# A change to a kernel

A Trainium2 kernel in raw Bass. Each change is traced through the code before it is run; then its result is given, and at the end why.

## The inputs

From the reference program:

~~~python
kernel_name = 'mk_xattn_seq_d2_seqx_r4_5b1a90'
~~~

The reference program's inputs, by name, type and shape:

~~~text
x: float32 [4, 1024, 320]
ctx_768: float32 [4, 64, 192]
L0_xattn_Wq: float32 [320, 320]
L0_xattn_Wk: float32 [192, 320]
L0_xattn_Wv: float32 [192, 320]
L0_xattn_Wo: float32 [320, 320]
L0_xattn_bo: float32 [320]
L1_xattn_Wq: float32 [320, 320]
L1_xattn_Wk: float32 [192, 320]
L1_xattn_Wv: float32 [192, 320]
L1_xattn_Wq_ca: float32 [4, 320]
L1_xattn_Wk_ca: float32 [192, 320]
L1_xattn_Wv_ca: float32 [192, 320]
L1_xattn_Wout: float32 [320, 320]
L1_xattn_b_out: float32 [320]
~~~

## The kernel

This version passes the check below. Parts that the changes do not touch are left out, as marked.

~~~python
from contextlib import ExitStack
import concourse.bass as bass
from concourse import mybir
F32 = mybir.dt.float32
F32R = mybir.dt.float32r
ALU = mybir.AluOpType
ACT = mybir.ActivationFunctionType
AX = mybir.AxisListType
B, S, F, C, NK = 4, 1024, 320, 192, 64
P = 128
HALF = 512
H0, D0 = 20, 16
H1, D1 = 8, 40
T = 4
K1 = NK - T
PAIRS0, PAIRS1 = H0 // 2, H1 // 2
GROUP = 4
QT = HALF // P
KT = S // P
# ... lines 20 to 22 left out
HC = H1 * C
PC = 2 * C
HT = H1 * T
CH = C // 2 + 1
# ... lines 27 to 29 left out
COMBOS = [(0, 0), (0, 1), (1, 1), (1, 2), (2, 3)]
FT = [P, P, F - 2 * P]
QS0_ROWS = 3 * 32 + H0
SLOTS = 4
class Ring:
# ... lines 35 to 40 left out
    def bank(self, *name):
        return self.banks[self.at[name] % len(self.banks)]
# ... lines 43 to 47 left out
    def wait_full(self, eng, b, *name):
        i = self.at[name]
        eng.wait_ge(self.full[i % len(self.banks)], b * self.per + (i // len(self.banks) + 1))
    def read(self, ins, *name):
        ins.then_inc(self.free[self.at[name] % len(self.banks)], 1)
    def wait_read(self, eng, b, *name):
        i = self.at[name]
        eng.wait_ge(self.free[i % len(self.banks)], b * self.per + (i // len(self.banks) + 2))
    def wait_before(self, eng, b, s, *name):
        if s:
            self.wait_read(eng, b, *name)
        else:
            eng.wait_ge(self.free[(len(self.names) - 1) % len(self.banks)], b * self.per + 1)
# ... lines 61 to 72 left out
def ring1_order():
    for s in range(2):
        yield from (("q", s, t) for t in range(3))
# ... lines 76 to 93 stand in the diff
            return ctx.enter_context(nc.sbuf_tensor(name, shape, dt))
        def sem(name):
            return ctx.enter_context(nc.semaphore(name))
# ... lines 97 to 99 left out
        CAS = sb("pCAS", [96, HC], F32R)
# ... lines 101 to 103 left out
        KB0H, KB0L = sb("pKB0H", [P, 3, 8, NK], F32R), sb("pKB0L", [P, 3, 8, NK], F32R)
        KB1H, KB1L = sb("pKB1H", [P, 3, 3, NK], F32R), sb("pKB1L", [P, 3, 3, NK], F32R)
        V0, V1 = sb("pV0", [P, F]), sb("pV1", [P, len(COMBOS), P])
# ... lines 107 to 110 left out
        bank = [ctx.enter_context(nc.psum_tensor(f"pbank{i}", [P, HALF], F32)) for i in range(4)]
        loaded, filled, read = sem("pro_loaded"), sem("pro_filled"), sem("pro_read")
        own, const_ready, zeroed = sem("pro_dve_done"), sem("pro_const_ready"), sem("pro_zeroed")
        weights_hi = sem("pro_weights_hi")
        stored, blocks_out = sem("pro_stored"), sem("pro_blocks_out")
# ... lines 116 to 119 left out
        def _(sp):
# ... lines 121 to 123 left out
            for b in range(B):
                sp.dma_start(scr["KS1"][b], zero1[:]).then_inc(stored, 16)
            sp.wait_ge(const_ready, 2)
            for b in range(B):
                sp.dma_start(scr["KS0"][b, 96:96 + H0], onesr0[:].bitcast(F32)).then_inc(stored, 16)
            sp.wait_ge(stored, 16 * 2 * B)
            for b in range(B):
# ... lines 131 to 137 stand in the diff
                        sp.dma_start(scr["KS0"][b, 32 * seg:32 * seg + 32, p, :],
                                     src[32 * j:32 * j + 32, t, 2 * j:2 * j + 2, :].bitcast(F32)
                                     .rearrange("p a k -> p (a k)")).then_inc(blocks_out, 16)
                sp.dma_start(scr["KB1"][b], KB1H[:].bitcast(F32)).then_inc(blocks_out, 16)
                for seg, src in enumerate((KB1H, KB1H, KB1L)):
                    for h in range(H1):
                        t, j = h // 3, h % 3
                        sp.dma_start(scr["KS1"][b, D1 * seg:D1 * seg + D1, h // 2, h % 2,
                                                NK * (h % 2):NK * (h % 2) + NK],
                                     src[D1 * j:D1 * j + D1, t, j, :].bitcast(F32)).then_inc(blocks_out, 16)
                sp.dma_start(scr["V0"][b], V0[:]).then_inc(blocks_out, 16)
# ... lines 149 to 156 left out
        def _(pool):
            nc.gpsimd.memset(zero1[:], 0.0).then_inc(zeroed, 1)
        @block.scalar
        def _(act):
# ... lines 161 to 165 left out
        def _(pe):
# ... lines 167 to 262 left out
def layers(nc, a, scr, w, out):
    with ExitStack() as ctx:
        def sb(name, shape, dt=F32):
            return ctx.enter_context(nc.sbuf_tensor(name, shape, dt))
        def sem(name):
            return ctx.enter_context(nc.semaphore(name))
        bank = [ctx.enter_context(nc.psum_tensor(f"bank{i}", [P, HALF], F32)) for i in range(8)]
        R0 = Ring(ring0_order(), bank[0:3], [sem(f"l0_bank{i}_full") for i in range(3)],
                  [sem(f"l0_bank{i}_read") for i in range(3)])
        R1 = Ring(ring1_order(), bank[4:7], [sem(f"l1_bank{i}_full") for i in range(3)],
                  [sem(f"l1_bank{i}_read") for i in range(3)])
        sums0, sums1 = bank[3], bank[7]
        WqH, WqL, WoH, WoL, W1H, W1L, W2H, W2L, EX = (
            w[k] for k in ("Wq0H", "Wq0L", "Wo0H", "Wo0L", "W1H", "W1L", "W2H", "W2L", "EX"))
        bo0, bo1 = sb("bo0_sb", [P, 3]), sb("bo1_sb", [P, 3])
# ... lines 278 to 284 stand in the diff
        KS1 = sb("KS1_sb", [P, PAIRS1, 2, P], F32R)
        V1 = sb("V1_sb", [P, len(COMBOS), P])
# ... lines 287 to 292 stand in the diff
        QS0 = sb("QS0", [QS0_ROWS, 2 * GROUP, HALF], F32R)
        nmax0 = sb("nmax0", [P, QT, H0])
        nmaxT0 = sb("nmaxT0", [H0, HALF], F32R)
        P0 = sb("P0", [P, SLOTS, HALF])
        rec0 = sb("rec0", [P, P])
        x1T = sb("x1T", [P, 3, S])
        X1H, X1L = sb("X1H", [P, 3, HALF], F32R), sb("X1L", [P, 3, HALF], F32R)
        q1H, q1L = sb("q1H", [P, 3, HALF], F32R), sb("q1L", [P, 3, HALF])
# ... lines 301 to 306 left out
        GS = sb("GS", [97, S], F32R)
        X1N = sb("X1N", [P, KT, H1, D1 + 1])
        cmax2, cmax = sb("cmax2", [P, HC // P, 2]), sb("cmax", [P, HC // P])
        cmaxT = sb("cmaxT", [HC // P, P], F32R)
        PCA = P1
# ... lines 312 to 318 stand in the diff
        P3S = X1H
        const_here, const_set = sem("const_here"), sem("const_set")
        pack0_here, pack1_here, x_here = sem("pack0_here"), sem("pack1_here"), [sem(f"x_here{s}") for s in range(2)]
# ... lines 322 to 327 stand in the diff
        o1_hi, o1_lo = sem("o1_hi"), sem("o1_lo")
        cmax_ready, cas_here, pca_used = sem("cmax_ready"), sem("cas_here"), sem("pca_used")
        dve_ca, act_ca, out_done = sem("dve_ca"), sem("act_ca"), sem("out_done")
# ... lines 331 to 336 left out
        ACT_CA = PAIRS1 + 2 + 1
        with nc.Block() as first:
# ... lines 339 to 351 stand in the diff
                sp.dma_start(dst[:], a[k]).then_inc(const_here, 16)
            def load_queries0(b, s, t):
                if t == 2:
                    R0.wait_read(sp, b, "sT", s, GROUP - 1)
                else:
                    R0.wait_read(sp, b, "q", s, t)
                for p in pairs_of(t):
                    j = p - GROUP * t
                    for seg, src in enumerate((q0H, q0L, q0H)):
                        sp.dma_start(QS0[32 * seg:32 * seg + 32, GROUP * (t % 2) + j].bitcast(F32),
                                     src[32 * j:32 * j + 32, t].bitcast(F32)).then_inc(qs0_here[t], 16)
            def load_maxima0(t):
                n, g = len(pairs_of(t)), GROUP * (t % 2)
                sp.dma_start(QS0[96:96 + H0, g:g + n].bitcast(F32),
                             nmaxT0[:].bitcast(F32).unsqueeze(1).to_broadcast([H0, n, HALF])).then_inc(qs0_here[t], 16)
            def load_queries1(b, s, p):
                if p >= 2:
                    R1.wait_read(sp, b, "sT", s, p - 2)
                for i in range(2):
                    t, j = (2 * p + i) // 3, (2 * p + i) % 3
                    for seg, src in enumerate((q1H, q1L, q1H)):
                        sp.dma_start(QS1[D1 * seg:D1 * seg + D1, p % 2, i].bitcast(F32),
                                     src[D1 * j:D1 * j + D1, t].bitcast(F32)).then_inc(qs1_here[p], 16)
# ... lines 375 to 414 stand in the diff
            nc.gpsimd.memset(GS[96:97].bitcast(F32), 1.0).then_inc(const_set, 1)
            pool.wait_ge(const_set, 1)
            nc.gpsimd.memset(X1N[:], 1.0).then_inc(const_set, 1)
# ... lines 418 to 452 stand in the diff
                u = b * 2 + s
                for t in range(3):
                    act.wait_ge(sums0_done, u * 4 + t + 1)
                    for p in pairs_of(t):
                        R0.wait_full(act, b, "sT", s, p)
                        R0.read(nc.scalar.activation(P0[:, p % SLOTS], R0.bank("sT", s, p)[:], ACT.Exp, scale=SCALE0),
# ... lines 459 to 472 stand in the diff
                    act.wait_ge(qs1_here[p], u * (16 * QG1) + 1)
                act.wait_ge(gs_here, u * 48 + 1)
                for t in range(3):
                    R1.wait_full(act, b, "q", s, t)
                    nc.scalar.copy(q1H[0:MQ1[t], t], R1.bank("q", s, t)[0:MQ1[t]]).then_inc(q1_hi, 1)
                for qt in range(QT):
                    R1.wait_full(act, b, "xn", s, qt)
# ... lines 480 to 504 stand in the diff
                        R1.wait_full(act, b, "csT", p, kt)
                        R1.read(nc.scalar.activation(PCA[:, n % SLOTS, 0:PC], R1.bank("csT", p, kt)[:, 0:PC], ACT.Exp,
                                                     scale=SCALE1), "csT", p, kt)
# ... lines 508 to 513 stand in the diff
                    nc.scalar.copy(hsT[:, c, 0:2], bk[:, 0:2]).then_inc(act_ca, 1)
# ... lines 515 to 543 stand in the diff
                        for t in range(2):
                            qt = 2 * qp + i
                            R0.wait_full(dve, b, "max", s, qt, t)
# ... lines 547 to 555 left out
            def normalize0(b, s):
# ... lines 557 to 560 left out
                for c in range(QT):
# ... lines 562 to 568 left out
                    ins = nc.vector.tensor_tensor(o, o, rec.rearrange("p (t c) -> p t c", t=3), ALU.mult)
# ... lines 570 to 573 left out
                for t in range(3):
                    dve.wait_ge(o0_hi, u * 3 + (t + 1))
# ... lines 576 to 586 stand in the diff
                    .then_inc(x1_lo, 1)
                nc.vector.tensor_tensor(X1H[64:P, 2], x1T[64:P, 2, half(s)], X1H[64:P, 2].bitcast(F32), ALU.subtract)\
                    .then_inc(x1_lo, 1)
                for t in range(3):
                    dve.wait_ge(q1_hi, u * 3 + (t + 1))
# ... lines 592 to 604 stand in the diff
                R1.wait_read(dve, b, "pv", s, 2)
                r = ROWS1[0]
                for c in range(QT):
# ... lines 608 to 614 left out
                    ins = nc.vector.tensor_tensor(o, o, rec.rearrange("p (t c) -> p t c", t=3), ALU.mult)
# ... lines 616 to 619 left out
                for t in range(3):
                    r = ROWS1[t]
# ... lines 622 to 634 stand in the diff
                        R1.read(nc.vector.tensor_reduce(cmax2[:, m, s:s + 1], R1.bank("cmax", m, s)[:], axis=AX.X,
# ... lines 636 to 641 stand in the diff
                    done[0] += 1
                    dve.wait_ge(dve_ca, b * DVE_CA + done[0])
# ... lines 644 to 659 left out
                pf = p3[:].rearrange("p c h t -> p c (h t)")
                link(nc.vector.tensor_copy(P3[:, :, 0], pf))
# ... lines 662 to 681 stand in the diff
            pe.wait_ge(const_set, 3)
            def products(ring, b, name, rows, parts, cols=HALF):
                ring.wait_free(pe, b, *name)
                for i, (lhsT, rhs) in enumerate(parts):
                    last = nc.tensor.matmul(ring.bank(*name)[0:rows, 0:cols], lhsT, rhs, start=(i == 0),
                                            stop=(i == len(parts) - 1))
                ring.filled(last, *name)
# ... lines 689 to 699 stand in the diff
                    for i in range(2):
# ... lines 701 to 713 stand in the diff
                for qt in range(QT):
                    last = nc.tensor.transpose(R0.bank("maxT", s)[0:H0, P * qt:P * qt + P], nmax0[:, qt], ident[:])
                R0.filled(last, "maxT", s)
            def attend0(b, s):
                u = b * 2 + s
                pe.wait_ge(sums0_read, u * 2 + 1)
                for t in range(3):
                    pe.wait_ge(qs0_here[t], u * (16 * QG0[t]) + 16 * QG0[t] + 1)
                    for p in pairs_of(t):
                        products(R0, b, ("sT", s, p), P, [(KS0[:, p], QS0[:, GROUP * (t % 2) + p - GROUP * t])])
                    for p in pairs_of(t):
                        R0.wait_read(pe, b, "sT", s, p)
                    R0.wait_free(pe, b, "pv", s, t)
                    for j in range(GROUP):
                        p = GROUP * t + j % len(pairs_of(t))
                        last = nc.tensor.matmul(R0.bank("pv", s, t)[32 * j:32 * j + 32], V0[:, 32 * p:32 * p + 32],
                                                P0[:, p % SLOTS], start=True, stop=True)
                    R0.filled(last, "pv", s, t)
                    for p in pairs_of(t):
                        for c in range(QT):
                            last = nc.tensor.matmul(sums0[32 * c:32 * c + 32, 0:P], OH0[:, p],
# ... lines 735 to 741 stand in the diff
                    if c < QT - 1:
                        R0.wait_free(pe, b, "rec", s, c)
                        dst = R0.bank("rec", s, c)[:, 0:3 * P]
                    else:
                        dst = sums0[:, P:4 * P]
                    for t in range(3):
                        last = nc.tensor.matmul(dst[:, P * t:P * t + P], E0[32 * c:32 * c + H0, P * t:P * t + P],
                                                rec0[32 * c:32 * c + H0], start=True, stop=True)
                    if c < QT - 1:
# ... lines 751 to 760 stand in the diff
                    products(R1, b, ("q", s, t), MQ1[t],
                             split_parts(W1H, W1L, X1H, X1L, slice(120 * t, 120 * t + MQ1[t])))
                for qt in range(QT):
                    R1.wait_free(pe, b, "xn", s, qt)
                    for t in range(3):
                        r = FT[t]
# ... lines 767 to 772 stand in the diff
                    R1.wait_free(pe, b, "max", s, qt)
# ... lines 774 to 781 left out
                R1.wait_free(pe, b, "maxT", s)
# ... lines 783 to 793 stand in the diff
                    r = ROWS1[t]
                    products(R1, b, ("pv", s, t), r, [(V1[:, i, 0:r], P1[:, p]) for i, (tt, p) in enumerate(COMBOS)
                                                      if tt == t])
                pe.wait_ge(sums1_read, b * USES1 + 2 * s + 1)
                for p in range(PAIRS1):
                    for c in range(QT):
# ... lines 800 to 805 stand in the diff
                    if c < QT - 1:
                        R1.wait_free(pe, b, "rec", s, c)
                        dst = R1.bank("rec", s, c)[0:r, 0:3 * P]
                    else:
                        dst = sums1[0:r, P:4 * P]
# ... lines 811 to 813 left out
                    if c < QT - 1:
# ... lines 815 to 834 stand in the diff
                    if kt == 0:
                        pe.wait_ge(sums1_read, b * USES1 + (4 + p) + 1)
                    R1.wait_read(pe, b, "csT", p, kt)
                    for i in range(2):
                        last = nc.tensor.matmul(sums1[64 * i:64 * i + D1 + 1, 0:C], X1N[:, kt, 2 * p + i],
# ... lines 840 to 852 stand in the diff
                    for p in range(PAIRS1):
                        last = nc.tensor.transpose(R1.bank("cnat", c)[0:CH, P * p:P * p + P],
# ... lines 855 to 866 left out
                for c in range(2):
                    R1.wait_read(pe, b, "cnT", c)
                    for t in range(3):
                        r = FT[t]
# ... lines 871 to 894 stand in the diff
        w = {}
        for k, n in (("Wq0", F), ("Wo0", 3 * P), ("W1", 368), ("W2", F)):
            for part in "HL":
                w[k + part] = ctx.enter_context(nc.sbuf_tensor(f"{k}{part}", [P, 3, n], F32R))
# ... lines 899 to 912 left out
def shape_constants():
# ... lines 914 to 916 left out
    part = np.arange(P)
# ... lines 918 to 990 left out
    wo = host(L0_xattn_Wo)
# ... lines 992 to 1017 left out
~~~

## The check

Each version is built for the chip and then run in the instruction-level simulator with its race detector on. The run must end, and the outputs must be finite and agree with the reference within bounds. A version can fail by a data race, a semaphore race, a deadlock, NaN or inf, wrong values, a read of memory that it has not written, or a refusal by the build. The simulator fills memory that was never written with NaN and refuses most reads of bytes that still belong to an earlier tile.

## Change 1, to the kernel above

~~~diff
--- before.py
+++ after.py
@@ -76,18 +76,27 @@
         yield from (("xn", s, qt) for qt in range(QT))
         yield from (("max", s, qt) for qt in range(QT))
         yield ("maxT", s)
+        if s == 1:
+            yield from (("cmax", m, i) for m in range(HC // P) for i in range(2))
+            yield ("cmaxT",)
         yield from (("sT", s, p) for p in range(PAIRS1))
         yield from (("pv", s, t) for t in range(3))
         yield from (("rec", s, t) for t in range(3))
         yield from (("wo", s, t) for t in range(3))
-    yield from (("cmax", m, s) for m in range(HC // P) for s in range(2))
-    yield ("cmaxT",)
     yield from (("csT", p, kt) for p in range(PAIRS1) for kt in range(KT))
     yield from (("cnat", c) for c in range(2))
     yield from (("cnT", c) for c in range(2))
     yield ("cs3",)
     yield from (("cexp", s) for s in range(2))
     yield from (("fin", s, t) for s in range(2) for t in range(3))
+LAYER0 = [("load0", 0)] + [(k, s) for s in range(2)
+                           for k in ("project0", "maxima0", "attend0", "normalize0", "output0")]
+BOTH = [("handover", 0), ("load0", 0), ("project1", 0), ("project0", 0), ("maxima1", 0), ("maxima0", 0),
+        ("scores1", 0), ("attend0", 0), ("values1", 0), ("normalize0", 0), ("normalize1", 0), ("output0", 0),
+        ("output1", 0), ("project1", 1), ("project0", 1), ("maxima1", 1), ("channel_maxima", 0), ("maxima0", 1),
+        ("scores1", 1), ("channel_shift", 0), ("attend0", 1), ("values1", 1), ("normalize0", 1), ("normalize1", 1),
+        ("output0", 1), ("output1", 1), ("channel_values", 0), ("channel_values", 1), ("tokens", 0),
+        ("spread", 0), ("final", 0), ("final", 1)]
 def prologue(nc, a, scr, w):
     with ExitStack() as ctx:
         def sb(name, shape, dt=F32):
@@ -131,7 +140,7 @@
                 sp.dma_start(scr["KS1"][b, 3 * D1:P], onesr1[:].bitcast(F32)).then_inc(stored, 16)
             for b in range(B):
                 sp.wait_ge(read, 15 + 3 * (b + 1))
-                sp.dma_start(scr["KB0"][b], KB0H[:].bitcast(F32)).then_inc(blocks_out, 16)
+                sp.dma_start(scr["KB0"][b], KB0H[:].bitcast(F32).rearrange("p t h k -> p (t h) k")[:, 0:H0]).then_inc(blocks_out, 16)
                 for seg, src in enumerate((KB0H, KB0H, KB0L)):
                     for p in range(PAIRS0):
                         t, j = p // GROUP, p % GROUP
@@ -278,7 +287,7 @@
         ident = sb("ident_sb", [P, P])
         OH0, OH1 = sb("OH0_sb", [P, PAIRS0, 32]), sb("OH1_sb", [P, PAIRS1, 32])
         E0, E1 = sb("E0_sb", [P, 3 * P]), sb("E1_sb", [P, 3 * P])
-        KB0 = sb("KB0_sb", [P, 3, 8, NK], F32R)
+        KB0 = sb("KB0_sb", [P, H0, NK], F32R)
         KS0 = sb("KS0_sb", [QS0_ROWS, PAIRS0, P], F32R)
         V0 = sb("V0_sb", [P, F])
         KB1 = sb("KB1_sb", [P, 3, 3, NK], F32R)
@@ -287,6 +296,7 @@
         A3 = sb("A3_sb", [P, 3, HT])
         VW = sb("VW_sb", [96, F], F32R)
         CAS = sb("CAS_sb", [97, HC], F32R)
+        X = sb("X_sb", [P, 3, S])
         XH, XL = sb("XH", [P, 3, HALF], F32R), sb("XL", [P, 2, HALF], F32R)
         q0H, q0L = sb("q0H", [P, 3, HALF], F32R), sb("q0L", [P, 3, HALF])
         o0 = q0L
@@ -312,7 +322,7 @@
         CO = sb("CO", [P, PAIRS1, C])
         crec = sb("crec", [CH, 2, H1])
         hs = sb("hs", [CH, 2, H1, D1])
-        hsT = sb("hsT", [P, 2, 3, CH])
+        hsT = q1L[:, 0:2, 0:3 * CH].rearrange("p c (t n) -> p c t n", t=3)
         m3, s3, r3 = sb("m3", [CH, 2, H1]), sb("s3", [CH, 2, H1]), sb("r3", [CH, 2, H1])
         d3, e3, p3 = sb("d3", [CH, 2, H1, T]), sb("e3", [CH, 2, H1, T]), sb("p3", [CH, 2, H1, T])
         P3 = sb("P3", [CH, 2, 3, HT], F32R)
@@ -322,6 +332,7 @@
         x_hi, x_lo, q0_hi = sem("x_hi"), sem("x_lo"), sem("q0_hi")
         qs0_here = [sem(f"qs0_here{t}") for t in range(3)]
         sums0_done, sums0_read, o0_hi, o0_lo = sem("sums0_done"), sem("sums0_read"), sem("o0_hi"), sem("o0_lo")
+        x1_here = sem("x1_here")
         x1_hi, x1_lo, q1_hi = sem("x1_hi"), sem("x1_lo"), sem("q1_hi")
         gs_here, qs1_here = sem("gs_here"), [sem(f"qs1_here{i}") for i in range(PAIRS1)]
         sums1_done, sums1_read = sem("sums1_done"), sem("sums1_read")
@@ -339,13 +350,29 @@
             @first.sync
             def _(sp):
                 for x in R0.free + R1.free + qs0_here + qs1_here + [gs_here, sums0_read, sums0_done, sums1_read,
-                                                                    pca_used, out_done]:
+                                                                    pca_used, out_done, x1_here]:
                     sp.sem_inc(x, 1)
         block = ctx.enter_context(nc.Block())
+        def pairs_of_part(part):
+            return range(2 * part, 2 * part + 2)
         def pairs_of(t):
             return range(GROUP * t, min(GROUP * t + GROUP, PAIRS0))
         def half(s):
             return slice(s * HALF, (s + 1) * HALF)
+        def scratch(k, b):
+            return scr[k][bass.ds(b, 1)].squeeze(0)
+        def run(eng, steps):
+            def go(name, b, s):
+                if name in steps:
+                    steps[name](b, s)
+            for name, s in LAYER0:
+                go(name, 0, s)
+            with eng.Fori(0, B - 1) as b:
+                for name, s in BOTH:
+                    go(name, b + 1 if name.endswith("0") else b, s)
+            for name, s in BOTH:
+                if not name.endswith("0"):
+                    go(name, B - 1, s)
         @block.sync
         def _(sp):
             for dst, k in consts:
@@ -375,40 +402,48 @@
             def load_maxima1(p):
                 sp.dma_start(QS1[3 * D1:P, p % 2].bitcast(F32),
                              nmaxT1[:].bitcast(F32).unsqueeze(1).to_broadcast([H1, 2, HALF])).then_inc(qs1_here[p], 16)
-            with sp.Fori(0, B) as b:
-                for s in range(2):
-                    load_queries0(b, s, 0)
-                    load_queries0(b, s, 1)
-                    R0.wait_read(sp, b, "maxT", s)
-                    load_maxima0(0)
-                    load_maxima0(1)
-                    load_queries0(b, s, 2)
-                    load_maxima0(2)
+            def project0(b, s):
+                load_queries0(b, s, 0)
+                load_queries0(b, s, 1)
+            def maxima0(b, s):
+                R0.wait_read(sp, b, "maxT", s)
+                load_maxima0(0)
+                load_maxima0(1)
+            def attend0(b, s):
+                load_queries0(b, s, 2)
+                load_maxima0(2)
+            def handover(b, _):
                 R1.wait_before(sp, b, 0)
                 for dst, k in ((KB1, "KB1"), (KS1, "KS1"), (V1, "V1"), (A3, "A3"), (VW, "VW")):
                     d = dst[:] if k in ("V1", "A3") else dst[:].bitcast(F32)
-                    sp.dma_start(d, scr[k][bass.ds(b, 1)].squeeze(0)).then_inc(pack1_here, 16)
-                sp.dma_start(CAS[0:96].bitcast(F32), scr["CAS"][bass.ds(b, 1)].squeeze(0)).then_inc(pack1_here, 16)
-                for s in range(2):
-                    R1.wait_read(sp, b, "q", s, 2)
-                    for seg, src in enumerate((q1H, q1L, q1H)):
-                        sp.dma_start(GS[HT * seg:HT * seg + HT, half(s)].bitcast(F32),
-                                     src[96:P, 2].bitcast(F32)).then_inc(gs_here, 16)
-                    load_queries1(b, s, 0)
-                    load_queries1(b, s, 1)
-                    R1.wait_read(sp, b, "maxT", s)
-                    load_maxima1(0)
-                    load_maxima1(1)
-                    for p in range(2, PAIRS1):
-                        load_queries1(b, s, p)
-                        load_maxima1(p)
+                    sp.dma_start(d, scratch(k, b)).then_inc(pack1_here, 16)
+                sp.dma_start(CAS[0:96].bitcast(F32), scratch("CAS", b)).then_inc(pack1_here, 16)
+            def project1(b, s):
+                R1.wait_read(sp, b, "q", s, 2)
+                for seg, src in enumerate((q1H, q1L, q1H)):
+                    sp.dma_start(GS[HT * seg:HT * seg + HT, half(s)].bitcast(F32),
+                                 src[96:P, 2].bitcast(F32)).then_inc(gs_here, 16)
+                load_queries1(b, s, 0)
+                load_queries1(b, s, 1)
+            def maxima1(b, s):
+                R1.wait_read(sp, b, "maxT", s)
+                load_maxima1(0)
+                load_maxima1(1)
+            def scores1(b, s):
+                for p in range(2, PAIRS1):
+                    load_queries1(b, s, p)
+                    load_maxima1(p)
+            def channel_shift(b, _):
                 R1.wait_read(sp, b, "cmaxT")
                 sp.dma_start(CAS[96:97].bitcast(F32), cmaxT[:].bitcast(F32)).then_inc(cas_here, 16)
-                for s in range(2):
-                    R1.wait_read(sp, b, "fin", s, 2)
-                    cols = bass.ds(b * S + s * HALF, HALF)
-                    sp.dma_start(out[:, 0:2, cols], x1T[:, 0:2, half(s)]).then_inc(out_done, 16)
-                    sp.dma_start(out[0:FT[2], 2, cols], x1T[0:FT[2], 2, half(s)]).then_inc(out_done, 16)
+            def final(b, s):
+                R1.wait_read(sp, b, "fin", s, 2)
+                cols = bass.ds(b * S + s * HALF, HALF)
+                sp.dma_start(out[:, 0:2, cols], x1T[:, 0:2, half(s)]).then_inc(out_done, 16)
+                sp.dma_start(out[0:FT[2], 2, cols], x1T[0:FT[2], 2, half(s)]).then_inc(out_done, 16)
+            run(sp, {"project0": project0, "maxima0": maxima0, "attend0": attend0, "handover": handover,
+                     "project1": project1, "maxima1": maxima1, "scores1": scores1, "channel_shift": channel_shift,
+                     "final": final})
             sp.wait_ge(out_done, B * 16 * 4 + 1)
         @block.gpsimd
         def _(pool):
@@ -418,35 +453,37 @@
             pool.wait_ge(const_set, 2)
             nc.gpsimd.memset(CO[:], 0.0).then_inc(const_set, 1)
             pool.wait_ge(const_set, 3)
-            with pool.Fori(0, B) as b:
-                R0.wait_before(pool, b, 0)
-                pool.wait_ge(out_done, b * (16 * 4) + 1)
+            def load0(b, _):
+                pool.wait_ge(x1_here, b * 2 + 1)
                 for s in range(2):
-                    pool.dma_start(x1T[:, :, half(s)], a["xT"][:, :, bass.ds(b * S + s * HALF, HALF)]).then_inc(x_here[s], 16)
+                    pool.dma_start(X[:, :, half(s)], a["xT"][:, :, bass.ds(b * S + s * HALF, HALF)])\
+                        .then_inc(x_here[s], 16)
                 for dst, k in ((KB0, "KB0"), (KS0, "KS0")):
-                    pool.dma_start(dst[:].bitcast(F32), scr[k][bass.ds(b, 1)].squeeze(0)).then_inc(pack0_here, 16)
-                pool.dma_start(V0[:], scr["V0"][bass.ds(b, 1)].squeeze(0)).then_inc(pack0_here, 16)
-                for s in range(2):
-                    if s:
-                        pool.wait_ge(x_lo, b * 4 + 2)
-                    pool.wait_ge(x_hi, b * 2 + (s + 1))
-                    nc.gpsimd.tensor_tensor(XL[:], x1T[:, 0:2, half(s)], XH[:, 0:2].bitcast(F32), ALU.subtract)\
-                        .then_inc(x_lo, 1)
-                    pool.wait_ge(x_lo, b * 4 + (2 * s + 1))
-                    nc.gpsimd.tensor_tensor(XH[64:P, 2], x1T[64:P, 2, half(s)], XH[64:P, 2].bitcast(F32), ALU.subtract)\
-                        .then_inc(x_lo, 1)
+                    pool.dma_start(dst[:].bitcast(F32), scratch(k, b)).then_inc(pack0_here, 16)
+                pool.dma_start(V0[:], scratch("V0", b)).then_inc(pack0_here, 16)
+            def project0(b, s):
+                pool.wait_ge(x_hi, b * 2 + (s + 1))
+                if s:
+                    pool.wait_ge(x_lo, b * 4 + 2)
+                nc.gpsimd.tensor_tensor(XL[:], X[:, 0:2, half(s)], XH[:, 0:2].bitcast(F32), ALU.subtract)\
+                    .then_inc(x_lo, 1)
+                pool.wait_ge(x_lo, b * 4 + (2 * s + 1))
+                nc.gpsimd.tensor_tensor(XH[64:P, 2], X[64:P, 2, half(s)], XH[64:P, 2].bitcast(F32), ALU.subtract)\
+                    .then_inc(x_lo, 1)
+            run(pool, {"load0": load0, "project0": project0})
         @block.scalar
         def _(act):
             act.wait_ge(const_set, 3)
-            def queries0(b, s):
+            def project0(b, s):
                 u = b * 2 + s
                 act.wait_ge(x_here[s], b * 16 + 16)
                 R0.wait_before(act, b, s, "wo", 0, 2)
-                nc.scalar.copy(XH[:], x1T[:, :, half(s)]).then_inc(x_hi, 1)
+                nc.scalar.copy(XH[:], X[:, :, half(s)]).then_inc(x_hi, 1)
                 for t in range(3):
                     act.wait_ge(qs0_here[t], u * (16 * QG0[t]) + 1)
                     R0.wait_full(act, b, "q", s, t)
                     nc.scalar.copy(q0H[0:FT[t], t], R0.bank("q", s, t)[0:FT[t]]).then_inc(q0_hi, 1)
+            def maxima0(b, s):
                 R0.wait_full(act, b, "maxT", s)
                 R0.read(nc.scalar.copy(nmaxT0[:], R0.bank("maxT", s)[0:H0]), "maxT", s)
             def attend0(b, s):
@@ -459,14 +496,18 @@
                                 "sT", s, p)
                     R0.wait_full(act, b, "pv", s, t)
                     R0.read(nc.scalar.copy(o0[:, t], R0.bank("pv", s, t)[:]), "pv", s, t)
-            def split0(b, s):
+            def normalize0(b, s):
                 act.wait_ge(sums0_read, (b * 2 + s) * 2 + 2 + 1)
                 for t in range(3):
                     nc.scalar.copy(XH[:, t], o0[:, t]).then_inc(o0_hi, 1)
-            def queries1(b, s):
-                u = b * 2 + s
-                for t in range(3):
-                    R0.wait_read(act, b, "wo", s, t)
+            def handover(b, _):
+                act.wait_ge(out_done, b * (16 * 4) + 1)
+                for s in range(2):
+                    R0.wait_read(act, b, "wo", s, 2)
+                    nc.scalar.copy(x1T[:, :, half(s)], X[:, :, half(s)]).then_inc(x1_here, 1)
+            def project1(b, s):
+                u = b * 2 + s
+                act.wait_ge(x1_here, b * 2 + 3)
                 R1.wait_before(act, b, s, "wo", 0, 2)
                 nc.scalar.copy(X1H[:], x1T[:, :, half(s)]).then_inc(x1_hi, 1)
                 for p in range(PAIRS1):
@@ -480,25 +521,29 @@
                     R1.read(nc.scalar.copy(X1N[:, s * QT + qt, :, 0:D1],
                                            R1.bank("xn", s, qt)[:, 0:F].rearrange("p (h d) -> p h d", h=H1)),
                             "xn", s, qt)
+            def maxima1(b, s):
                 R1.wait_full(act, b, "maxT", s)
                 R1.read(nc.scalar.copy(nmaxT1[:], R1.bank("maxT", s)[0:H1]), "maxT", s)
-            def attend1(b, s):
-                u = b * 2 + s
+            def scores1(b, s):
                 R1.wait_before(act, b, s, "wo", 0, 2)
                 for p in range(PAIRS1):
                     R1.wait_full(act, b, "sT", s, p)
                     R1.read(nc.scalar.activation(P1[:, p], R1.bank("sT", s, p)[:], ACT.Exp, scale=SCALE1), "sT", s, p)
+            def values1(b, s):
+                u = b * 2 + s
                 act.wait_ge(gs_here, u * 48 + 48 + 1)
                 for t in range(3):
                     R1.wait_full(act, b, "pv", s, t)
                     R1.read(nc.scalar.copy(o1[0:ROWS1[t], t], R1.bank("pv", s, t)[0:ROWS1[t]]), "pv", s, t)
+            def normalize1(b, s):
                 act.wait_ge(sums1_read, b * USES1 + (2 * s + 2) + 1)
                 for t in range(3):
                     nc.scalar.copy(X1H[0:ROWS1[t], t], o1[0:ROWS1[t], t]).then_inc(o1_hi, 1)
-            def channels(b):
+            def channel_shift(b, _):
                 R1.wait_full(act, b, "cmaxT")
                 R1.read(nc.scalar.copy(cmaxT[:], R1.bank("cmaxT")[0:HC // P, 0:P]), "cmaxT")
-                for p in range(PAIRS1):
+            def channel_values(b, part):
+                for p in pairs_of_part(part):
                     for kt in range(KT):
                         n = p * KT + kt
                         act.wait_ge(pca_used, b * (PAIRS1 * KT) + max(n - SLOTS + 1, 0) + 1)
@@ -508,6 +553,7 @@
                     act.wait_ge(pca_used, b * (PAIRS1 * KT) + KT * (p + 1) + 1)
                     nc.scalar.copy(CO[0:D1 + 1, p], sums1[0:D1 + 1, 0:C]).then_inc(act_ca, 1)
                     nc.scalar.copy(CO[64:64 + D1 + 1, p], sums1[64:64 + D1 + 1, 0:C]).then_inc(sums1_read, 1)
+            def tokens(b, _):
                 for c in range(2):
                     R1.wait_full(act, b, "cnT", c)
                     bk = R1.bank("cnT", c)[:, 0:3 * CH].rearrange("p (t c) -> p t c", t=3)
@@ -515,29 +561,26 @@
                     R1.read(nc.scalar.copy(hsT[0:FT[2], c, 2], bk[0:FT[2], 2]), "cnT", c)
                 R1.wait_read(act, b, "cs3")
                 nc.scalar.activation(e3[:], d3[:], ACT.Exp, scale=SCALE1).then_inc(act_ca, 1)
+            def spread(b, _):
                 for s in range(2):
                     R1.wait_full(act, b, "cexp", s)
                     R1.read(nc.scalar.copy(P3S[0:96, s], R1.bank("cexp", s)[0:96]), "cexp", s)
-            with act.Fori(0, B) as b:
-                for s in range(2):
-                    queries0(b, s)
-                    attend0(b, s)
-                    split0(b, s)
-                for s in range(2):
-                    queries1(b, s)
-                    attend1(b, s)
-                channels(b)
+            run(act, {"handover": handover, "project0": project0, "maxima0": maxima0, "attend0": attend0, "normalize0": normalize0,
+                      "project1": project1, "maxima1": maxima1, "scores1": scores1, "values1": values1,
+                      "normalize1": normalize1, "channel_shift": channel_shift, "channel_values": channel_values,
+                      "tokens": tokens, "spread": spread})
         @block.vector
         def _(dve):
             dve.wait_ge(const_here, 16 * len(consts))
             dve.wait_ge(const_set, 3)
-            def queries0(b, s):
+            def project0(b, s):
                 u = b * 2 + s
                 for t in range(3):
                     dve.wait_ge(q0_hi, u * 3 + (t + 1))
                     r = FT[t]
                     R0.read(nc.vector.tensor_tensor(q0L[0:r, t].bitcast(F32R), R0.bank("q", s, t)[0:r], q0H[0:r, t].bitcast(F32),
                                                     ALU.subtract), "q", s, t)
+            def maxima0(b, s):
                 R0.wait_before(dve, b, s, "maxT", 0)
                 for qp in range(QT // 2):
                     for i in range(2):
@@ -576,11 +619,13 @@
                     dst = XL[:, t] if t < 2 else XH[64:P, 2]
                     r = slice(0, P) if t < 2 else slice(64, P)
                     nc.vector.tensor_tensor(dst, o0[r, t], XH[r, t].bitcast(F32), ALU.subtract).then_inc(o0_lo, 1)
+            def output0(b, s):
                 for t in range(3):
                     R0.wait_full(dve, b, "wo", s, t)
-                    R0.read(nc.vector.scalar_tensor_tensor(x1T[:, t, half(s)], R0.bank("wo", s, t)[:], bo0[:, t:t + 1],
-                                                           x1T[:, t, half(s)], ALU.add, ALU.add), "wo", s, t)
-            def queries1(b, s):
+                    x = X[:, t, half(s)]
+                    R0.read(nc.vector.scalar_tensor_tensor(x, R0.bank("wo", s, t)[:], bo0[:, t:t + 1], x, ALU.add,
+                                                           ALU.add), "wo", s, t)
+            def project1(b, s):
                 u = b * 2 + s
                 dve.wait_ge(x1_hi, u + 1)
                 nc.vector.tensor_tensor(X1L[:, 0:2], x1T[:, 0:2, half(s)], X1H[:, 0:2].bitcast(F32), ALU.subtract)\
@@ -592,13 +637,14 @@
                     r = MQ1[t]
                     R1.read(nc.vector.tensor_tensor(q1L[0:r, t].bitcast(F32R), R1.bank("q", s, t)[0:r], q1H[0:r, t].bitcast(F32),
                                                     ALU.subtract), "q", s, t)
+            def maxima1(b, s):
                 R1.wait_before(dve, b, s, "maxT", 0)
                 for qt in range(QT):
                     R1.wait_full(dve, b, "max", s, qt)
                     R1.read(nc.vector.tensor_reduce(
                         nmax1[:, qt], R1.bank("max", s, qt)[:].rearrange("p (h k) -> p h k", k=NK)[:, :, 0:K1],
                         axis=AX.X, op=ALU.max, negate=True), "max", s, qt)
-            def attend1(b, s):
+            def normalize1(b, s):
                 u = b * 2 + s
                 dve.wait_ge(sums1_done, u * 2 + 1)
                 nc.vector.reciprocal(rec1[:], sums1[:, 0:P]).then_inc(sums1_read, 1)
@@ -622,13 +668,14 @@
                     dve.wait_ge(o1_hi, u * 3 + (t + 1))
                     nc.vector.tensor_tensor(X1L[0:r, t], o1[0:r, t], X1H[0:r, t].bitcast(F32), ALU.subtract)\
                         .then_inc(o1_lo, 1)
+            def output1(b, s):
                 for t in range(3):
                     r = FT[t]
                     R1.wait_full(dve, b, "wo", s, t)
                     x = x1T[0:r, t, half(s)]
                     R1.read(nc.vector.scalar_tensor_tensor(x, R1.bank("wo", s, t)[0:r], bo1[0:r, t:t + 1], x, ALU.add,
                                                            ALU.add), "wo", s, t)
-            def channels(b):
+            def channel_maxima(b, _):
                 for m in range(HC // P):
                     for s in range(2):
                         R1.wait_full(dve, b, "cmax", m, s)
@@ -636,6 +683,7 @@
                                                         op=ALU.max), "cmax", m, s)
                 R1.wait_read(dve, b, "cmax", HC // P - 1, 1)
                 nc.vector.tensor_reduce(cmax[:], cmax2[:], axis=AX.X, op=ALU.max, negate=True).then_inc(cmax_ready, 1)
+            def tokens(b, _):
                 done = [0]
                 def link(ins):
                     ins.then_inc(dve_ca, 1)
@@ -662,20 +710,15 @@
                 link(nc.vector.tensor_copy(P3[:, :, 2], pf))
                 link(nc.vector.tensor_tensor(P3[:, :, 1], pf, P3[:, :, 0].bitcast(F32), ALU.subtract))
                 assert done[0] == DVE_CA
-                for s in range(2):
-                    for t in range(3):
-                        r = FT[t]
-                        x = x1T[0:r, t, half(s)]
-                        R1.wait_full(dve, b, "fin", s, t)
-                        R1.read(nc.vector.tensor_tensor(x, R1.bank("fin", s, t)[0:r], x, ALU.add), "fin", s, t)
-            with dve.Fori(0, B) as b:
-                for s in range(2):
-                    queries0(b, s)
-                    normalize0(b, s)
-                for s in range(2):
-                    queries1(b, s)
-                    attend1(b, s)
-                channels(b)
+            def final(b, s):
+                for t in range(3):
+                    r = FT[t]
+                    x = x1T[0:r, t, half(s)]
+                    R1.wait_full(dve, b, "fin", s, t)
+                    R1.read(nc.vector.tensor_tensor(x, R1.bank("fin", s, t)[0:r], x, ALU.add), "fin", s, t)
+            run(dve, {"project0": project0, "maxima0": maxima0, "normalize0": normalize0, "output0": output0,
+                      "project1": project1, "maxima1": maxima1, "normalize1": normalize1, "output1": output1,
+                      "channel_maxima": channel_maxima, "tokens": tokens, "final": final})
         @block.tensor
         def _(pe):
             pe.wait_ge(const_here, 16 * len(consts))
@@ -689,11 +732,13 @@
             def split_parts(WH, WL, XH, XL, m):
                 return ([(WH[:, k, m], XH[:, k]) for k in range(3)] + [(WH[:, k, m], XL[:, k]) for k in range(2)]
                         + [(WL[:, k, m], XH[:, k]) for k in range(2)] + [(WL[0:64, 2, m], XH[0:64, 2])])
-            def scores0(b, s):
+            def project0(b, s):
                 u = b * 2 + s
                 pe.wait_ge(x_lo, u * 2 + 2)
                 for t in range(3):
                     products(R0, b, ("q", s, t), FT[t], split_parts(WqH, WqL, XH, XL, slice(P * t, P * t + FT[t])))
+            def maxima0(b, s):
+                u = b * 2 + s
                 pe.wait_ge(q0_hi, u * 3 + 3)
                 pe.wait_ge(pack0_here, b * 48 + 48)
                 for qp in range(QT // 2):
@@ -701,13 +746,13 @@
                         qt = 2 * qp + i
                         for t in range(2):
                             products(R0, b, ("max", s, qt, t), P,
-                                     [(q0H[:, t, P * qt:P * qt + P], KB0[:, t].rearrange("p h k -> p (h k)"))])
+                                     [(q0H[:, t, P * qt:P * qt + P], KB0[:, 8 * t:8 * t + 8].rearrange("p h k -> p (h k)"))])
                     R0.wait_free(pe, b, "max2", s, qp)
                     for i in range(2):
                         qt = 2 * qp + i
                         last = nc.tensor.matmul(R0.bank("max2", s, qp)[:, 256 * i:256 * i + 256],
                                                 q0H[0:64, 2, P * qt:P * qt + P],
-                                                KB0[0:64, 2, 0:4].rearrange("p h k -> p (h k)"), start=True, stop=True)
+                                                KB0[0:64, 16:H0].rearrange("p h k -> p (h k)"), start=True, stop=True)
                     R0.filled(last, "max2", s, qp)
                 R0.wait_read(pe, b, "max2", s, QT // 2 - 1)
                 R0.wait_free(pe, b, "maxT", s)
@@ -735,7 +780,7 @@
                                                     P0[:, p % SLOTS, P * c:P * c + P], start=(p == 0),
                                                     stop=(p == PAIRS0 - 1))
                     last.then_inc(sums0_done, 1)
-            def output0(b, s):
+            def normalize0(b, s):
                 u = b * 2 + s
                 pe.wait_ge(sums0_read, u * 2 + 1 + 1)
                 for c in range(QT):
@@ -751,10 +796,12 @@
                         R0.filled(last, "rec", s, c)
                     else:
                         last.then_inc(sums0_done, 1)
+            def output0(b, s):
+                u = b * 2 + s
                 pe.wait_ge(o0_lo, u * 3 + 3)
                 for t in range(3):
                     products(R0, b, ("wo", s, t), P, split_parts(WoH, WoL, XH, XL, slice(P * t, P * t + P)))
-            def scores1(b, s):
+            def project1(b, s):
                 u = b * 2 + s
                 pe.wait_ge(x1_lo, u * 2 + 2)
                 for t in range(3):
@@ -767,6 +814,8 @@
                         last = nc.tensor.transpose(R1.bank("xn", s, qt)[:, P * t:P * t + r],
                                                    x1T[0:r, t, s * HALF + P * qt:s * HALF + P * qt + P], ident[0:r, 0:r])
                     R1.filled(last, "xn", s, qt)
+            def maxima1(b, s):
+                u = b * 2 + s
                 pe.wait_ge(q1_hi, u * 3 + 3)
                 pe.wait_ge(pack1_here, b * 96 + 96)
                 for qt in range(QT):
@@ -783,11 +832,12 @@
                 for qt in range(QT):
                     last = nc.tensor.transpose(R1.bank("maxT", s)[0:H1, P * qt:P * qt + P], nmax1[:, qt], ident[:])
                 R1.filled(last, "maxT", s)
-            def attend1(b, s):
+            def scores1(b, s):
                 u = b * 2 + s
                 for p in range(PAIRS1):
                     pe.wait_ge(qs1_here[p], u * (16 * QG1) + 16 * QG1 + 1)
                     products(R1, b, ("sT", s, p), P, [(KS1[:, p, i], QS1[:, p % 2, i]) for i in range(2)])
+            def values1(b, s):
                 for p in range(PAIRS1):
                     R1.wait_read(pe, b, "sT", s, p)
                 for t in range(3):
@@ -800,6 +850,7 @@
                         last = nc.tensor.matmul(sums1[32 * c:32 * c + 32, 0:P], OH1[:, p], P1[:, p, P * c:P * c + P],
                                                 start=(p == 0), stop=(p == PAIRS1 - 1))
                 last.then_inc(sums1_done, 1)
+            def normalize1(b, s):
                 pe.wait_ge(sums1_read, b * USES1 + (2 * s + 1) + 1)
                 r = ROWS1[0]
                 for c in range(QT):
@@ -815,20 +866,24 @@
                         R1.filled(last, "rec", s, c)
                     else:
                         last.then_inc(sums1_done, 1)
+            def output1(b, s):
+                u = b * 2 + s
                 pe.wait_ge(o1_lo, u * 3 + 3)
                 for t in range(3):
                     m = slice(P * t, P * t + FT[t])
                     parts = [(W[0:ROWS1[k], k, m], X[0:ROWS1[k], k]) for W, X in
                              ((W2H, X1H), (W2H, X1L), (W2L, X1H)) for k in range(3)]
                     products(R1, b, ("wo", s, t), FT[t], parts)
-            def channels(b):
+            def channel_maxima(b, _):
                 pe.wait_ge(gs_here, b * 96 + 96 + 1)
                 for m in range(HC // P):
                     for s in range(2):
                         products(R1, b, ("cmax", m, s), P, [(CAS[0:HT, P * m:P * m + P], GS[0:HT, half(s)])])
+            def channel_shift(b, _):
                 pe.wait_ge(cmax_ready, b + 1)
                 R1.wait_free(pe, b, "cmaxT")
                 R1.filled(nc.tensor.transpose(R1.bank("cmaxT")[0:HC // P, 0:P], cmax[:], ident[:]), "cmaxT")
+            def channel_values(b, part):
                 pe.wait_ge(cas_here, b * 16 + 16)
                 def values(p, kt):
                     n = p * KT + kt
@@ -840,13 +895,14 @@
                                                 PCA[:, n % SLOTS, C * i:C * i + C], start=(kt == 0),
                                                 stop=(kt == KT - 1))
                     last.then_inc(pca_used, 1)
-                steps = [(p, kt) for p in range(PAIRS1) for kt in range(KT)]
+                steps = [(p, kt) for p in pairs_of_part(part) for kt in range(KT)]
                 for n, (p, kt) in enumerate(steps):
                     products(R1, b, ("csT", p, kt), P, [(GS[:, P * kt:P * kt + P], CAS[:, PC * p:PC * p + PC])], PC)
                     if n >= 2:
                         values(*steps[n - 2])
                 values(*steps[-2])
                 values(*steps[-1])
+            def tokens(b, _):
                 pe.wait_ge(sums1_read, b * USES1 + USES1 + 1)
                 for c in range(2):
                     R1.wait_free(pe, b, "cnat", c)
@@ -871,24 +927,21 @@
                         last = nc.tensor.matmul(R1.bank("cs3")[0:CH, HT * c:HT * c + HT], hsT[0:r, c, t], A3[0:r, t],
                                                 start=(t == 0), stop=(t == 2))
                 R1.filled(last, "cs3")
+            def spread(b, _):
                 pe.wait_ge(dve_ca, b * DVE_CA + DVE_CA)
                 for s in range(2):
                     products(R1, b, ("cexp", s), 96, [(P3[:, s].rearrange("p g k -> p (g k)"), EX[:, s])])
-                for s in range(2):
-                    R1.wait_read(pe, b, "cexp", s)
-                    for t in range(3):
-                        products(R1, b, ("fin", s, t), FT[t], [(VW[:, P * t:P * t + FT[t]], P3S[0:96, s])])
-            with pe.Fori(0, B) as b:
-                for s in range(2):
-                    scores0(b, s)
-                    attend0(b, s)
-                    output0(b, s)
-                for s in range(2):
-                    scores1(b, s)
-                    attend1(b, s)
-                channels(b)
+            def final(b, s):
+                R1.wait_read(pe, b, "cexp", s)
+                for t in range(3):
+                    products(R1, b, ("fin", s, t), FT[t], [(VW[:, P * t:P * t + FT[t]], P3S[0:96, s])])
+            run(pe, {"project0": project0, "maxima0": maxima0, "attend0": attend0, "normalize0": normalize0,
+                     "output0": output0, "project1": project1, "maxima1": maxima1, "scores1": scores1,
+                     "values1": values1, "normalize1": normalize1, "output1": output1,
+                     "channel_maxima": channel_maxima, "channel_shift": channel_shift,
+                     "channel_values": channel_values, "tokens": tokens, "spread": spread, "final": final})
 def program(nc, a, out):
-    shapes = {"KB0": [P, 3, 8, NK], "KS0": [QS0_ROWS, PAIRS0, P], "V0": [P, F], "KB1": [P, 3, 3, NK],
+    shapes = {"KB0": [P, H0, NK], "KS0": [QS0_ROWS, PAIRS0, P], "V0": [P, F], "KB1": [P, 3, 3, NK],
               "KS1": [P, PAIRS1, 2, P], "V1": [P, len(COMBOS), P], "A3": [P, 3, HT], "VW": [96, F], "CAS": [96, HC]}
     scr = {k: nc.dram_tensor(f"scratch_{k}", [B] + s, F32, kind="Internal").ap() for k, s in shapes.items()}
     with ExitStack() as ctx:
~~~

### Trace

1. The hunks in order:
- `ring1_order`: 24 `cmax` names and `cmaxT` move inside `s == 1`, between `maxT` and `sT`. Lists `LAYER0` and `BOTH` are new.
- Prologue: the `KB0` store takes 20 heads. `KB0` becomes `[P, H0, NK]`.
- New `X` `[P, 3, S]`. `hsT` becomes a view of `q1L`. Semaphore `x1_here` is new and starts at 1.
- `run` issues batch b of layer 1 with batch b+1 of layer 0, on five queues.
- SP: the loop body is cut into steps. Pool: `load0` waits on `x1_here`, and x goes into `X`.
- ACT: `handover` copies `X` to `x1T`; `project1` waits on `x1_here`.
- DVE: `output0` updates `X`; the other bodies are split.
- PE: `KB0` indexing changes and the bodies are split. The scratch shape of `KB0` changes.

2. KB0. `rearrange("p t h k -> p (t h) k")[:, 0:H0]` keeps flat heads 0 to 19. The reads are `8 * t:8 * t + 8` for t = 0, 1, which give 512 columns each, and `16:H0`, which gives 4 × 64 = 256 columns. The old reads were `[:, t]` and `[0:64, 2, 0:4]`, the same heads. The scratch, store and load all have shape [128, 20, 64]. This closes at `"KB0": [P, H0, NK]`.

3. Space. `X` adds 3 × 1024 × 4 = 12288 bytes per partition. `KB0` gives back 1024, and `hsT` gives back 2 × 3 × 97 × 4 = 2328. The net growth is 8936 bytes. Several allocations are left out, so no total can be formed and no finding rests on it.

4. `hsT` over `q1L`. The view `[:, 0:2, 0:291]` splits into 3 × 97 and lies inside 512 columns. Could a DMA still be reading `q1L` when ACT writes `hsT` in `tokens`? The readers post `gs_here` and `qs1_here`. PE waits `qs1_here[p]` in `scores1` and ACT waits `gs_here` in `values1`, both ahead of the `cnT` fill that ACT waits for. The next write of `q1L` follows a later `q` fill on PE, issued after the `cs3` matmuls that read `hsT`. The alias closes there.

5. X and the handover. For batch 0, `load0` waits `x1_here >= 1`, met by the initial increment. For batch 1 it waits for 3, which needs both copies of `handover(0)`. Each copy waits `R0.wait_read(act, b, "wo", s, 2)`. Are the t = 0 and t = 1 updates of `X` covered? They are earlier instructions on the DVE queue, which the Trainium skill describes as strict FIFO; its Vector page warns that a same-engine read after write needs a semaphore, but here a different engine waits for the completion of a later Vector instruction. The skill gives no blanket promise of the order. A small doubt stays open.

6. Does `load0(1)` overwrite `KB0`, `KS0` or `V0` while PE uses them? PE reads them before the `wo` products of the same half, and the copies of both halves follow the reads of those products. `x1T` is free for `handover(b)` because of `act.wait_ge(out_done, b * (16 * 4) + 1)`: with b = 1 it needs 65, the initial 1 and the four stores of batch 0. Both close.

7. Ring 1 counts. Each half has 3 `q`, 4 `xn`, 4 `max`, 1 `maxT`, 4 `sT`, 3 `pv`, 3 `rec` and 3 `wo`, 25 names. HC / P = 1536 / 128 = 12, hence 24 `cmax` and 1 `cmaxT`. The rest is 32 `csT`, 2 `cnat`, 2 `cnT`, 1 `cs3`, 2 `cexp` and 6 `fin`. The sum is 50 + 25 + 45 = 120, which is 40 per bank on three banks, so the period is unchanged. New indices for s = 1: `q` 25–27, `xn` 28–31, `max` 32–35, `maxT` 36, `cmax` 37–60, `cmaxT` 61, `sT` 62–65, `pv` 66–68.

8. Does the issue order on PE follow that ring order? `BOTH` has `("maxima1", 1), ("channel_maxima", 0), ("maxima0", 1), ("scores1", 1), ("channel_shift", 0)`. PE therefore fills 37–60 in `channel_maxima`, then 62, 63, 64, 65 in `scores1`, and only then 61 in `channel_shift`. The ring puts `cmaxT` before `sT`; the queue puts it after.

9. Which waits feel this? The banks are 61 % 3 = 1, 62 → 2, 63 → 0, 64 → 1, 65 → 2. So `sT` p = 2 (index 64) takes the bank that `cmaxT` (index 61) is to have used just before it. `products` begins with `ring.wait_free(pe, b, *name)`. The body of `wait_free` is left out. The printed counts fix what its use needs: `wait_read` asks for i // 3 + 2, one initial increment plus every read up to and including name i, so freedom for name i is i // 3 + 1. For index 64 at b = 0 that is 22.

10. The value of `free[1]` at that moment: the initial 1 (`R0.free + R1.free` in the first block), plus reads of indices 1, 4, …, 58, which are 20. The total is 21. The read that would make 22 is that of index 61: `R1.read(nc.scalar.copy(cmaxT[:], ...), "cmaxT")`, in ACT's `channel_shift`. It waits `R1.wait_full(act, b, "cmaxT")`, and that fill is the PE transpose in PE's `channel_shift`, behind the stopped wait on the same queue.

11. Can another read supply the missing count? The next names on bank 1 are 64, the one waiting, and 67 (`pv` t = 1), issued by PE later still. Neither can be filled first. ACT is itself in `scores1`, at `R1.wait_full(act, b, "sT", 1, 2)`, which asks `full[1] >= 22`, while the fills there are 21. ACT's `channel_shift` also stands after its `scores1`. SP has passed `load_queries1` for p = 2 and 3, since it waits only for the reads of indices 62 and 63: `free[2] >= 22` is met by 1 + 21, and `free[0] >= 23` by 1 + 22. Thus `qs1_here[2]` arrives and PE really does reach the `wait_free` of index 64.

12. Is the trip reached? For s = 0, nothing stands between `maxT` (11) and `sT` (12–15), and PE issues them in that order. The layer 0 part uses ring 0, whose names keep their order: `project0`, `maxima0`, `attend0`, `normalize0`, `output0`. `channel_maxima` at s = 1 waits `gs_here >= 97`, the initial 1 plus 6 × 16, all issued in the two `project1` steps. PE therefore arrives in `scores1(0, 1)` on the first loop trip.

13. Were `wait_free` weaker than the counts imply, ACT's full wait of step 11 would still need `full[1]` at 22, and PE's own fill of index 64 would meet it in place of `cmaxT`, a mix-up of names. The use of one free semaphore per bank in a passing kernel makes that reading unlikely.

14. Remaining places: `channel_values` waits `cas_here`, which SP posts after `cmaxT` is read, so it sits behind the stop. The loop values `b + 1` enter only multiplications and `bass.ds`.

15. Weighing: the deadlock on PE at `sT` (1, 2), waiting for a read of `cmaxT` which PE fills only later, holds on every schedule and in the first trip. The doubts of steps 3 and 5 are only possible. The forecast is a hang.

Verdict before the run: it deadlocks (chance of passing: 4 in 100).

### Result

The version deadlocked.

~~~text
DeadlockException: Deadlock detected!
simulate(): machine quiescent with 13 timeline(s) still parked — deadlock:
  Core 0: ACT waits for PE, PE waits for ACT.
  The program has branches, so an instruction said to be still to come may never run.
  Core 0: ACT is stuck at I-1555 (Activation, kernel.py:531): l1_bank1_full (Sem116) is 20 and must be >= 22. PE I-3201 (Matmult, kernel.py:729) adds 1 on each pass of its loop, and PE is stuck in that loop at I-3867; 79 more instructions would add to it.
  Core 0: PE is stuck at I-3867 (Matmult, kernel.py:729): l1_bank1_read (Sem119) is 21 and must be >= 22. ACT I-1343 (TensorCopy, kernel.py:521) adds 1 on each pass of its loop, and ACT is stuck in that loop at I-1555; 79 more instructions would add to it.
  Core 0: SP is stuck at I-985 (DMACopy
~~~

## Trying a fix

Step 10 found it. PE I-3867 waits for index 64: `l1_bank1_read` 21, needs 22. ACT I-1555 waits for that fill: `l1_bank1_full` 20 (indices 1 to 58), needs 22. SP's line is cut. Naming `cmaxT` after `sT` matches every queue's order in `BOTH`.

~~~diff
--- before.py
+++ after.py
@@ -79,6 +79,7 @@
         if s == 1:
             yield from (("cmax", m, i) for m in range(HC // P) for i in range(2))
+        yield from (("sT", s, p) for p in range(PAIRS1))
+        if s == 1:
             yield ("cmaxT",)
-        yield from (("sT", s, p) for p in range(PAIRS1))
         yield from (("pv", s, t) for t in range(3))
         yield from (("rec", s, t) for t in range(3))
~~~

For s = 1, `sT` becomes 61 to 64 and `cmaxT` 65, before `pv` at 66; the total stays 120. PE's wait for index 64 then needs the read of 61, which ACT makes first in `scores1`. Index 65 follows `sT` p = 1 on bank 2, also read there. No space changes. The risk is a fault hidden in the channel steps or later trips, where the `hsT` alias and the handover meet reused buffers; their printed waits appear sufficient. Chance of passing: 88 in 100.

The patched version passed the check.

The run confirms that the reordered ring ends in all trips with matching outputs, so the risk named for the later steps and the `hsT` alias did not show in the simulator; the patched version was not run on a chip. The patch cures the fault by agreeing the ring order with `BOTH`. It adds no wait, keeps the interleave of the two layers, and gives up no part of the change.

## Why change 1 failed

The code's rule decides the case: a ring name waits on counts that assume its bank is used in ring order, so each queue has to use the names of a bank in that order. Before the change, `cmax` and `cmaxT` followed both halves in ring and program alike.

A chip would hang too: the waits cannot be met, which the Trainium skill's page on debugging hangs lists as a cause. Not run on a chip.

The trace in hindsight. Steps 8 to 10 decided it. Step 11 is false in "the fills there are 21": `full` gets no initial increment, so it is 20. Step 13 is false in "PE's own fill of index 64 would meet it": that fill gives 21, below 22; even with a weaker `wait_free`, only the later `cmaxT` fill would bring it to 22. Step 9 inferred the left-out body of `wait_free`; the message bears it out. The doubts of steps 3 and 5 (space, the same-queue order of the `X` updates) are not faults the check finds, since the patched version keeps both and passes; the chip side of step 5 is not run.

To carry over. When the steps of a program that shares a ring of banks are reordered, list for each bank the order in which each queue fills or reads its names and compare it with the ring's order for that bank, name by name, at the places where the interleave moved one.
